# A change to a kernel

A Trainium2 kernel in Tile for eight cores. Each change is traced through the code before it is run; then its result is given, and at the end why.

## The inputs

From the reference program:

~~~python
kernel_name = 'mk_macaron_d1_jaxref_r4_257eb4'
_drawn_inputs = setup_float32
def setup_float32(seed: int=0):
    np.random.seed(seed)
    _w = jnp.asarray
    def _L0_attn_setup():
        import jax, jax.numpy as jnp
        import numpy as np
        MASK_VAL = -1000000000.0
        D_MODEL = 256
        N_HEADS = 16
        key = jax.random.key(0)
        ks = jax.random.split(key, 7)
        b, n, d = (2, 512, D_MODEL)
        def xavier(k, shape):
            fan_in, fan_out = (shape[1], shape[0])
            lim = float(np.sqrt(6.0 / (fan_in + fan_out)))
            return jax.random.uniform(k, shape, jnp.float32, -lim, lim)
        return {'x': jax.random.normal(ks[0], (b, n, d), jnp.float32), 'Wq': xavier(ks[1], (d, d)), 'bq': jnp.zeros((d,), jnp.float32), 'Wkv': xavier(ks[2], (2 * d, d)), 'bkv': jnp.zeros((2 * d,), jnp.float32), 'Wo': xavier(ks[3], (d, d)), 'bo': jnp.zeros((d,), jnp.float32)}
    _L0_attn_in = _L0_attn_setup()
    def _L0_ffn_setup():
        import jax, jax.numpy as jnp
        import numpy as np
        CAPACITY_FACTOR = 1.25
        key = jax.random.key(0)
        ks = jax.random.split(key, 6)
        B, S, H, E = (4, 1024, 256, 8)
        scale = 1.0 / np.sqrt(H)
        return {'tokens': jax.random.normal(ks[0], (B, S, H), dtype=jnp.float32), 'gate_w': jax.random.normal(ks[1], (E, H), dtype=jnp.float32) * scale, 'w1': jax.random.normal(ks[2], (E, H, H), dtype=jnp.float32) * scale, 'b1': jax.random.normal(ks[3], (E, H), dtype=jnp.float32) * 0.01, 'w2': jax.random.normal(ks[4], (E, H, H), dtype=jnp.float32) * scale, 'b2': jax.random.normal(ks[5], (E, H), dtype=jnp.float32) * 0.01}
    _L0_ffn_in = _L0_ffn_setup()
    _d = {'L0_attn_x': _L0_attn_in['x'], 'L0_attn_Wq': _L0_attn_in['Wq'], 'L0_attn_bq': _L0_attn_in['bq'], 'L0_attn_Wkv': _L0_attn_in['Wkv'], 'L0_attn_bkv': _L0_attn_in['bkv'], 'L0_attn_Wo': _L0_attn_in['Wo'], 'L0_attn_bo': _L0_attn_in['bo'], 'L0_ffn_gate_w': _L0_ffn_in['gate_w'], 'L0_ffn_w1': _L0_ffn_in['w1'], 'L0_ffn_b1': _L0_ffn_in['b1'], 'L0_ffn_w2': _L0_ffn_in['w2'], 'L0_ffn_b2': _L0_ffn_in['b2']}
    _x0 = _d['L0_attn_x']
    _d['L0_attn_x'] = jax.random.normal(jax.random.fold_in(jax.random.key(0), 1), (8, 1024, 256), dtype=_x0.dtype)
    del _x0
    return _d
def setup_float32(seed=0):
    import zlib
    import numpy as np
    out = dict(_drawn_inputs(seed))
    spreads = {'L0_attn_bq': (0.0, 0.8), 'L0_attn_bkv': (0.0, 0.1), 'L0_attn_bo': (0.0, 0.1)}
    factors = {}
    for name, (base, spread) in spreads.items():
        noise = np.random.default_rng([zlib.crc32(name.encode()), seed]).standard_normal(out[name].shape)
        drawn = base * np.exp(spread * noise) if base else spread * noise
        out[name] = jnp.asarray(drawn.astype(out[name].dtype))
    for name, factor in factors.items():
        out[name] = (out[name] * factor).astype(out[name].dtype)
    return out
def setup_inputs():
    return {k: jnp.asarray(v).astype(jnp.bfloat16) for k, v in setup_float32(0).items()}
~~~

## The kernel

This version passes the check below.

~~~python
from concourse import mybir, bass
from concourse.masks import make_identity
BF = mybir.dt.bfloat16
F32 = mybir.dt.float32
I32 = mybir.dt.int32
AF = mybir.ActivationFunctionType
ALU = mybir.AluOpType
AX = mybir.AxisListType
RANKS = [list(range(8))]
EPS = 1e-5
CAP = 1280.0
def input_shard_spec():
    return {"L0_attn_x": (("core_a", "core_b", "hbm"), None, None)}
class K:
    pass
CHUNKS = [[0], [1], [2, 3], [4, 5], [6, 7]]
CH = {t: (c, i) for c, ts in enumerate(CHUNKS) for i, t in enumerate(ts)}
def load_all(k):
    nc, c = k.nc, k.const
    ins = k.ins
    x = ins["L0_attn_x"]
    k.xs = [c.tile([128, len(ts), 256], BF, name=f"xs{i}") for i, ts in enumerate(CHUNKS)]
    k.wq = c.tile([128, 2, 256], BF, name="wq")
    k.wkv = c.tile([128, 4, 256], BF, name="wkv")
    k.wo = c.tile([128, 2, 256], BF, name="wo")
    k.gate = c.tile([8, 256], BF, name="gate")
    k.brow = c.tile([1, 4, 256], BF, name="brow")
    warm = c.tile([1, 2], F32, name="warm")
    nc.vector.memset(warm[:], 0.0)
    def ldx(i, eng):
        a, b = 128 * CHUNKS[i][0], 128 * CHUNKS[i][-1] + 128
        eng.dma_start(out=k.xs[i][:], in_=x[0, a:b, :].rearrange("(t p) d -> p t d", p=128))
    wkv = ins["L0_attn_Wkv"][:, :].rearrange("(o p) i -> p o i", p=128)
    ldx(0, nc.sync)
    nc.scalar.dma_start(out=k.wq[:], in_=ins["L0_attn_Wq"][:, :].rearrange("(o p) i -> p o i", p=128))
    nc.sync.dma_start(out=k.wkv[:, 0:2], in_=wkv[:, 0:2])
    k.bqkb = c.tile([128, 4], BF, name="bqkb")
    nc.scalar.dma_start(out=k.bqkb[:, 0:2], in_=ins["L0_attn_bq"][:].rearrange("(g p) -> p g", p=128))
    nc.scalar.dma_start(out=k.bqkb[:, 2:4], in_=ins["L0_attn_bkv"][0:256].rearrange("(g p) -> p g", p=128))
    nc.scalar.activation(warm[:], warm[:], AF.Exp)
    ldx(1, nc.sync)
    ldx(2, nc.sync)
    nc.sync.dma_start(out=k.wkv[:, 2:4], in_=wkv[:, 2:4])
def load_late(k, what):
    nc, ins = k.nc, k.ins
    if what in (3, 4):
        nc.vector.memset(k.xs[what][:, 0, 0:2], 0.0)
        a, b = 128 * CHUNKS[what][0], 128 * CHUNKS[what][-1] + 128
        nc.sync.dma_start(out=k.xs[what][:], in_=ins["L0_attn_x"][0, a:b, :].rearrange("(t p) d -> p t d", p=128))
        return
    nc.vector.memset(k.gate[:, 0:2], 0.0)
    nc.vector.memset(k.wo[:, 0, 0:2], 0.0)
    nc.vector.memset(k.brow[:, :, 0:2], 0.0)
    nc.sync.dma_start(out=k.gate[:], in_=ins["L0_ffn_gate_w"][:, :])
    nc.sync.dma_start(out=k.wo[:], in_=ins["L0_attn_Wo"][:, :].rearrange("(o p) i -> p o i", p=128))
    nc.sync.dma_start(out=k.brow[:, 2, :], in_=ins["L0_attn_bkv"][None, 256:512])
    nc.sync.dma_start(out=k.brow[:, 3, :], in_=ins["L0_attn_bo"][None, :])
def constants(k):
    nc, c = k.nc, k.const
    k.zer = c.tile([128, 512], BF, name="zer")
    nc.vector.memset(k.zer[:], 0.0)
    k.ident = c.tile([128, 128], BF, name="ident")
    make_identity(nc, k.ident[:])
    k.hsel = c.tile([128, 8], BF, name="hsel")
    nc.gpsimd.memset(k.hsel[:], 1.0)
    nc.gpsimd.affine_select(out=k.hsel[:], in_=k.hsel[:], compare_op=ALU.is_ge, fill=0.0, base=0, pattern=[[-16, 8]], channel_multiplier=1)
    nc.gpsimd.affine_select(out=k.hsel[:], in_=k.hsel[:], compare_op=ALU.is_ge, fill=0.0, base=15, pattern=[[16, 8]], channel_multiplier=-1)
    k.mhalf = c.tile([128, 2], F32, name="mhalf")
    nc.vector.memset(k.mhalf[:], -0.5)
    k.ones = c.tile([128, 128], BF, name="ones")
    nc.vector.memset(k.ones[:], 1.0)
    k.fail = c.tile([128, 1], BF, name="fail")
    nc.vector.memset(k.fail[:], 0.0)
    k.cm1 = c.tile([128, 8], F32, name="cm1")
    k.cm2 = c.tile([128, 8], F32, name="cm2")
    nc.vector.memset(k.cm1[:], 0.0)
    nc.vector.memset(k.cm2[:], 0.0)
    k.rstd = {}
    for i, ts in enumerate(CHUNKS):
        v = named(k, [128, len(ts), 24, 17], f"v{i}")
        nc.gpsimd.memset(v[:, :, :, 16], 1.0)
        vz = named(k, [128, len(ts), 8, 2, 17], f"vz{i}")
        nc.gpsimd.memset(vz[64:128, :, :, 0, :], 0.0)
        nc.gpsimd.memset(vz[0:64, :, :, 1, :], 0.0)
    k.l1s = c.tile([128, 8, 8], F32, name="l1s")
    for n, w in (("wqT", 256), ("wkT", 256), ("wvT", 256), ("woT", 264), ("wgl", 8)):
        setattr(k, n, c.tile([128, 2, w], BF, name=n))
def masks(k):
    nc, c = k.nc, k.const
    k.mask = c.tile([128, 192], BF, name="mask")
    nc.gpsimd.memset(k.mask[:], 1.0)
    for (p0, c0) in ((0, 0), (64, 0), (64, 64), (0, 128)):
        nc.gpsimd.affine_select(out=k.mask[p0:p0 + 64, c0:c0 + 64], in_=k.mask[p0:p0 + 64, c0:c0 + 64],
                                compare_op=ALU.is_ge, fill=0.0, base=0, pattern=[[1, 64]], channel_multiplier=-1)
def bias_cols(k):
    nc, c = k.nc, k.const
    k.bqk = c.tile([128, 4], F32, name="bqk")
    nc.gpsimd.tensor_copy(k.bqk[:], k.bqkb[:])
    k.hsel2 = c.tile([128, 8], BF, name="hsel2")
    nc.gpsimd.tensor_scalar(out=k.hsel2[:], in0=k.hsel[:], scalar1=10.25, scalar2=None, op0=ALU.mult)
def block_mask(k):
    nc, c = k.nc, k.const
    k.bm = c.tile([128, 8, 128], BF, name="bm")
    nc.vector.tensor_copy(k.bm[:], k.hsel[:].unsqueeze(2).to_broadcast([128, 8, 128]))
def named(k, shape, name):
    if name not in k.names:
        k.names[name] = k.const.tile(shape, BF, name=name)
    return k.names[name]
def psA(k, shape=(128, 512), dtype=F32):
    return k.pA.tile(list(shape), dtype, name="A", tag="A")
def psS(k, shape=(128, 2, 512), dtype=F32):
    return k.pS.tile(list(shape), dtype, name="S", tag="S")
def weights_qk(k, which):
    nc = k.nc
    src, dst = ((k.wq, k.wqT), (k.wkv, k.wkT))[which]
    ps = psA(k, (128, 1024), BF)
    for db in range(2):
        for ob in range(2):
            nc.tensor.transpose(ps[:, db * 256 + ob * 128: db * 256 + ob * 128 + 128], src[:, ob, db * 128:db * 128 + 128], k.ident[:])
    nc.scalar.copy(dst[:].rearrange("p d o -> p (d o)"), ps[:, 0:512])
def weights_v(k):
    nc = k.nc
    ps = psA(k, (128, 1024), BF)
    for db in range(2):
        for ob in range(2):
            nc.tensor.transpose(ps[:, db * 256 + ob * 128: db * 256 + ob * 128 + 128],
                                k.wkv[:, 2 + ob, db * 128:db * 128 + 128], k.ident[:])
    nc.scalar.copy(k.wvT[:], ps[:, 0:512].rearrange("p (d o) -> p d o", d=2))
def weights_rest(k):
    nc, c = k.nc, k.const
    gf = c.tile([8, 256], F32, name="gf")
    gm = c.tile([8, 1], F32, name="gm")
    nc.vector.tensor_reduce(out=gm[:], in_=k.gate[:], op=ALU.add, axis=AX.X)
    nc.vector.tensor_scalar(out=gm[:], in0=gm[:], scalar1=1.0 / 256.0, scalar2=None, op0=ALU.mult)
    nc.vector.tensor_scalar(out=gf[:], in0=k.gate[:], scalar1=gm[:, 0:1], scalar2=None, op0=ALU.subtract)
    ghl = c.tile([8, 2, 256], BF, name="ghl")
    nc.vector.tensor_copy(ghl[:, 0, :], gf[:])
    nc.vector.tensor_sub(ghl[:, 1, :], gf[:], ghl[:, 0, :])
    pg = psA(k, (128, 1024), BF)
    for i in range(2):
        for db in range(2):
            nc.tensor.transpose(pg[:, (i * 2 + db) * 8:(i * 2 + db) * 8 + 8], ghl[:, i, db * 128:db * 128 + 128], k.ident[0:8, 0:8])
    k.gT = c.tile([128, 2, 2, 8], BF, name="gT")
    nc.vector.tensor_copy(k.gT[:].rearrange("p a b e -> p (a b e)"), pg[:, 0:32])
def weights_out(k):
    nc, c = k.nc, k.const
    ps = psA(k, (128, 1024), BF)
    for fb in range(2):
        for ob in range(2):
            nc.tensor.transpose(ps[:, fb * 256 + ob * 128: fb * 256 + ob * 128 + 128],
                                k.wo[:, ob, fb * 128:fb * 128 + 128], k.ident[:])
    nc.vector.tensor_copy(k.woT[:, :, 0:256], ps[:, 0:512].rearrange("p (f o) -> p f o", f=2))
    pw = psA(k)
    for fb in range(2):
        n = 0
        for ob in range(2):
            for i in range(2):
                nc.tensor.matmul(pw[:, fb * 8:fb * 8 + 8], k.wo[:, ob, fb * 128:fb * 128 + 128], k.gT[:, i, ob, :],
                                 start=(n == 0), stop=(n == 3))
                n += 1
    for i in range(2):
        for b in range(2):
            nc.tensor.matmul(pw[:, 16 + i * 2 + b:17 + i * 2 + b], k.brow[:, 2 + i, b * 128:b * 128 + 128], k.ones[0:1, 0:1],
                             start=True, stop=True)
    wgf = c.tile([128, 2, 8], F32, name="wgf")
    bcol = c.tile([128, 4], BF, name="bcol")
    nc.vector.tensor_copy(wgf[:].rearrange("p a e -> p (a e)"), pw[:, 0:16])
    nc.vector.tensor_copy(bcol[:], pw[:, 16:20])
    nc.vector.tensor_copy(k.woT[:, :, 256:264], wgf[:])
    nc.vector.tensor_sub(k.wgl[:], wgf[:], k.woT[:, :, 256:264])
    pc = psA(k)
    nc.tensor.matmul(pc[0:1, 0:256], k.ones[0:1, 0:1], k.brow[:, 3, :], start=True, stop=False)
    nc.tensor.matmul(pc[0:1, 256:264], bcol[:, 2:3], k.gT[:, 0, 0, :], start=False, stop=False)
    nc.tensor.matmul(pc[0:1, 256:264], bcol[:, 3:4], k.gT[:, 0, 1, :], start=False, stop=False)
    nc.tensor.matmul(pc[0:1, 256:264], bcol[:, 2:3], k.gT[:, 1, 0, :], start=False, stop=False)
    nc.tensor.matmul(pc[0:1, 256:264], bcol[:, 3:4], k.gT[:, 1, 1, :], start=False, stop=False)
    for fb in range(2):
        nc.tensor.matmul(pc[0:1, 256:264], bcol[:, fb:fb + 1], k.wgl[:, fb, :], start=False, stop=False)
        nc.tensor.matmul(pc[0:1, 0:264], bcol[:, fb:fb + 1], k.woT[:, fb, :], start=False, stop=(fb == 1))
    cf = c.tile([1, 264], F32, name="cf")
    k.crow = c.tile([1, 2, 264], BF, name="crow")
    nc.vector.tensor_copy(cf[:], pc[0:1, 0:264])
    nc.vector.tensor_copy(k.crow[:, 0, :], cf[:])
    nc.vector.tensor_sub(k.crow[:, 1, :], cf[:], k.crow[:, 0, :])
    pb = psA(k)
    nc.tensor.matmul(pb[:, 0:264], k.ones[0:1, :], k.crow[:, 0, :], start=True, stop=False)
    nc.tensor.matmul(pb[:, 0:264], k.ones[0:1, :], k.crow[:, 1, :], start=False, stop=True)
    k.cb = c.tile([128, 264], F32, name="cb")
    nc.vector.tensor_copy(k.cb[:], pb[:, 0:264])
def ln_stats(k, c):
    nc, w = k.nc, k.work
    n = len(CHUNKS[c])
    xs = k.xs[c]
    t0 = CHUNKS[c][0]
    mv = k.const.tile([128, n, 2], F32, name=f"mv{c}")
    ve = k.const.tile([128, n], F32, name=f"ve{c}")
    for t in range(n):
        st = w.tile([128, 6], F32, name="st")
        nc.vector.bn_stats(out=st[:], in_=xs[:, t, :])
        nc.vector.bn_aggr(out=mv[:, t, :], in_=st[:])
    nc.vector.tensor_scalar(out=ve[:], in0=mv[:, :, 1], scalar1=EPS, scalar2=None, op0=ALU.add)
    rstd = k.const.tile([128, n], F32, name=f"rstd{c}")
    k.rstd[c] = rstd
    nc.gpsimd.tensor_tensor(out=rstd[:], in0=ve[:], in1=k.mhalf[:, 0:n], op=ALU.pow)
    k.mv[c], k.ve[c] = mv, ve
def ln_apply(k, c):
    nc = k.nc
    n = len(CHUNKS[c])
    t0 = CHUNKS[c][0]
    xs, mv = k.xs[c], k.mv[c]
    xn = k.const.tile([128, n, 256], BF, name=f"xn{c}")
    for t in range(n):
        nc.vector.tensor_scalar(out=xn[:, t, :], in0=xs[:, t, :], scalar1=mv[:, t, 0:1], scalar2=k.rstd[c][:, t:t + 1],
                                op0=ALU.subtract, op1=ALU.mult)
    k.xn[c] = xn
def xn_transpose(k, c, px):
    nc = k.nc
    n = len(CHUNKS[c])
    xn = k.xn[c]
    for t in range(n):
        for db in range(2):
            nc.tensor.transpose(px[:, db * 128 * n + t * 128:db * 128 * n + t * 128 + 128], xn[:, t, db * 128:db * 128 + 128], k.ident[:])
    xT = k.const.tile([128, 2, 128 * n], BF, name=f"xT{c}")
    nc.vector.tensor_copy(xT[:], px[:, 0:256 * n].rearrange("p (d n) -> p d n", d=2))
    k.xT[c] = xT
def qk_mm(k, c, which, ps):
    nc = k.nc
    m = 128 * len(CHUNKS[c])
    wT = (k.wqT, k.wkT)[which]
    for g in range(2):
        for db in range(2):
            nc.tensor.matmul(ps[:, g * m:g * m + m], wT[:, db, 128 * g:128 * g + 128], k.xT[c][:, db, :], start=(db == 0), stop=(db == 1))
def qk_evac(k, c, which, ps, act=False):
    nc = k.nc
    m = 128 * len(CHUNKS[c])
    dst = named(k, [128, 2, m], f"{'qk'[which]}T{c}")
    (k.qT, k.kT)[which][c] = dst
    if act:
        for g in range(2):
            nc.scalar.activation(dst[:, g, :], ps[:, g * m:g * m + m], AF.Identity, bias=k.bqk[:, 2 * which + g:2 * which + g + 1])
    else:
        nc.vector.tensor_tensor(out=dst[:], in0=ps[:, 0:2 * m].rearrange("p (g n) -> p g n", g=2),
                                in1=k.bqk[:, 2 * which:2 * which + 2].unsqueeze(2).to_broadcast([128, 2, m]), op=ALU.add)
def qk_part(k, c, which, ps, act=False):
    qk_mm(k, c, which, ps)
    qk_evac(k, c, which, ps, act)
def make_qb(k, c, mask):
    nc = k.nc
    for i, t in enumerate(CHUNKS[c]):
        qb = named(k, [128, 2, 8, 128], f"qB{t}")
        for g in range(2):
            nc.vector.tensor_tensor(out=qb[:, g], in0=k.qT[c][:, g, 128 * i:128 * i + 128].unsqueeze(1).to_broadcast([128, 8, 128]),
                                    in1=mask[:], op=ALU.mult)
        k.qB[t] = qb
def v_proj(k, c, act=False):
    nc = k.nc
    n = len(CHUNKS[c])
    xT = k.xT[c]
    v = named(k, [128, n, 24, 17], f"v{c}")
    k.v[c] = v
    wodd = k.wvT[:].rearrange("p d (q s j) -> p d q s j", s=2, j=16)
    for t in range(n):
        ps = psA(k)
        for db in range(2):
            nc.tensor.matmul(ps[:, 0:256], xT[:, db, t * 128:t * 128 + 128], k.wvT[:, db, :], start=(db == 0), stop=(db == 1))
        for half in range(2):
            src = t * 128 + 64 * (1 - half)
            for db in range(2):
                nc.tensor.matmul(ps[64 * half:64 * half + 64, 256:384], xT[:, db, src:src + 64], wodd[:, db, :, 1, :],
                                 start=(db == 0), stop=(db == 1))
        if act:
            nc.scalar.copy(v[:, t, :, 0:16], ps[:, 0:384].rearrange("p (h j) -> p h j", j=16))
        else:
            nc.vector.tensor_copy(v[:, t, :, 0:16], ps[:, 0:384].rearrange("p (h j) -> p h j", j=16))
    vz = named(k, [128, n, 8, 2, 17], f"vz{c}")
    k.vz[c] = vz
    nc.gpsimd.tensor_copy(vz[0:64, :, :, 0, :], v[0:64, :, 0:16:2, :])
    nc.gpsimd.tensor_copy(vz[64:128, :, :, 1, :], v[64:128, :, 16:24, :])
def gate1(k, c):
    nc, w = k.nc, k.work
    xT = k.xT[c]
    ps = psA(k)
    ts = CHUNKS[c]
    std = w.tile([128, 2], F32, name="std")
    nc.vector.tensor_mul(std[:, 0:len(ts)], k.ve[c][:], k.rstd[c][:])
    for t in range(len(ts)):
        m = 0
        for db in range(2):
            for i in range(2):
                nc.tensor.matmul(ps[:, 8 * t:8 * t + 8], xT[:, db, t * 128:t * 128 + 128], k.gT[:, i, db, :],
                                 start=(m == 0), stop=(m == 3))
                m += 1
    lg = w.tile([128, 2, 8], F32, name="lg")
    nc.vector.tensor_copy(lg[:, 0:len(ts)].rearrange("p t e -> p (t e)"), ps[:, 0:8 * len(ts)])
    for t in range(len(ts)):
        m8 = w.tile([128, 8], F32, name="m8")
        nc.vector.max(out=m8[:], in_=lg[:, t, :])
        nc.vector.scalar_tensor_tensor(out=k.cm1[:], in0=lg[:, t, :], scalar=m8[:, 1:2], in1=k.cm1[:], op0=ALU.is_ge, op1=ALU.add)
        nc.vector.tensor_scalar(out=k.l1s[:, ts[t], :], in0=lg[:, t, :], scalar1=std[:, t:t + 1], scalar2=None, op0=ALU.mult)
def keep_warm(k, n):
    for _ in range(n):
        k.nc.tensor.matmul(k.warm[:, 0, :], k.zer[:, 0:128], k.zer[:], start=True, stop=True)
def make_sets():
    sets = []
    for t in range(8):
        sets += [(t, "full", g, kt) for kt in range(t) for g in range(2)]
        sets += [(t, "diag", g, t) for g in range(2)]
    return sets
def emit_scores(k, *a):
    return scores_exp(k, *a, scores_mm(k, *a))
def scores_mm(k, t, kind, g, kt):
    nc = k.nc
    S = psS(k)
    c, i = CH[kt]
    ks = k.kT[c][:, g, 128 * i:128 * i + 128]
    if kind == "full":
        for b in range(2):
            nc.tensor.matmul(S[:, b, :], ks, k.qB[t][:, g, 4 * b:4 * b + 4].rearrange("p h n -> p (h n)"), start=True, stop=True)
        return S
    for step in range(4):
        for b in range(2):
            qv = k.qB[t][:, g, 4 * b:4 * b + 4].rearrange("p (a s) n -> p a s n", s=2)
            Sv = S[:, b, 0:384].rearrange("p (a n) -> p a n", a=2)
            if step == 0:
                nc.tensor.matmul(Sv[0:64, :, 0:128], ks[:, 0:64], qv[:, :, 0, :], start=True, stop=True)
            elif step == 1:
                nc.tensor.matmul(Sv[64:128, :, 64:128], ks[:, 64:128], qv[:, :, 0, 64:128], start=True, stop=True)
            elif step == 2:
                nc.tensor.matmul(Sv[0:64, :, 128:192], ks[:, 64:128], qv[:, :, 1, 64:128], start=True, stop=True)
            else:
                o = Sv[64:128].rearrange("p a (b n) -> p a b n", b=3)[:, :, 0:3:2, :]
                nc.tensor.matmul(o, ks[:, 0:64], qv[:, :, 1, :].rearrange("p a (b n) -> p a b n", b=2), start=True, stop=True)
    return S
def scores_exp(k, t, kind, g, kt, S):
    nc = k.nc
    P = k.pp.tile([128, 2, 512], BF, name="P", tag="P")
    if kind == "full":
        nc.scalar.activation(P[:], S[:], AF.Exp, scale=k.scale[CH[t][0]])
        return P
    nc.scalar.activation(P[:, :, 0:384], S[:, :, 0:384], AF.Exp, scale=k.scale[CH[t][0]])
    pv = P[:, :, 0:384].rearrange("p b (c n) -> p b c n", c=2)
    eng = nc.vector if t in (0, 1, 7) else nc.gpsimd
    eng.tensor_tensor(out=pv, in0=pv, in1=k.mask[:].unsqueeze(1).unsqueeze(1).to_broadcast([128, 2, 2, 192]), op=ALU.mult)
    return P
def get_acc(k, t):
    if t not in k.acc:
        a = psA(k)
        k.acc[t] = a
        k.nc.tensor.matmul(a[:, 0:272], k.zer[:, 0:128], k.zer[:, 0:272], start=True, stop=False, skip_group_check=True)
    return k.acc[t]
def emit_pv(k, t, kind, g, kt, P):
    nc = k.nc
    acc = get_acc(k, t)
    c, i = CH[kt]
    v = k.v[c][:, i]
    def mm(out, lhsT, rhs):
        nc.tensor.matmul(out, lhsT, rhs, start=False, stop=False, skip_group_check=True)
    if kind == "full":
        for j in range(8):
            h = 8 * g + j
            mm(acc[:, 17 * h:17 * h + 17], P[:, j // 4, 128 * (j % 4):128 * (j % 4) + 128], v[:, h, :])
    else:
        for j in range(4):
            q = 4 * g + j
            o = 192 * (j % 2)
            b = j // 2
            mm(acc[0:64, 34 * q:34 * q + 34], P[:, b, o:o + 64], k.vz[c][:, i, q].rearrange("p s j -> p (s j)"))
            mm(acc[64:128, 34 * q:34 * q + 17], P[:, b, o + 64:o + 128], v[:, 2 * q, :])
            mm(acc[64:128, 34 * q + 17:34 * q + 34], P[:, b, o + 128:o + 192], v[:, 16 + q, :])
def finish_norm(k, t, acc=None):
    nc, w = k.nc, k.work
    if acc is None:
        acc = k.acc.pop(t)
    av = acc[:, 0:272].rearrange("p (h j) -> p h j", h=16)
    rs = w.tile([128, 16], F32, name="rs")
    nc.vector.reciprocal(rs[:], av[:, :, 16])
    on = named(k, [128, 256], f"on{t}")
    nc.vector.tensor_tensor(out=on[:].rearrange("p (h j) -> p h j", h=16), in0=av[:, :, 0:16],
                            in1=rs[:].unsqueeze(2).to_broadcast([128, 16, 16]), op=ALU.mult)
    k.on[t] = on
def norm_mm(k, c, sq):
    nc = k.nc
    n = len(CHUNKS[c])
    ps = psA(k)
    for i in range(n):
        for which in range(2):
            for g in range(2):
                o = 32 * i + 16 * which + 8 * g
                nc.tensor.matmul(ps[:, o:o + 8], sq[:, which, g, 128 * i:128 * i + 128], (k.hsel, k.hsel2)[which][:], start=True, stop=True)
    return ps
def norm_finish(k, c, ps):
    nc, w = k.nc, k.work
    n = len(CHUNKS[c])
    mx = w.tile([128, 1], F32, name="mx")
    nc.vector.tensor_reduce(out=mx[:], in_=ps[:, 0:32 * n], op=ALU.max, axis=AX.X)
    nc.vector.scalar_tensor_tensor(out=k.fail[:], in0=mx[:], scalar=1024.0, in1=k.fail[:], op0=ALU.is_gt, op1=ALU.max)
    nc.tensor.matmul(ps[:, 64:65], k.ones[:], k.fail[:], start=True, stop=True)
    s = k.const.tile([128, 1], F32, name=f"scale{c}")
    nc.vector.tensor_scalar(out=s[:], in0=ps[:, 64:65], scalar1=0.0, scalar2=0.25 if c < 2 else 1.0, op0=ALU.is_le, op1=ALU.mult)
    if c < 2:
        k.scale[c] = s[:, 0:1]
    else:
        k.scale[c] = 0.25
        bmf = k.const.tile([128, 8, 128], BF, name="bmf", tag="bmf")
        nc.vector.tensor_scalar(out=bmf[:], in0=k.bm[:], scalar1=s[:, 0:1], scalar2=None, op0=ALU.mult)
        make_qb(k, c, bmf)
def norm_check(k, c, sq):
    norm_finish(k, c, norm_mm(k, c, sq))
def squares(k, c, eng):
    nc = k.nc
    sq = k.work.tile([128, 2, 2, 128 * len(CHUNKS[c])], BF, name="sq")
    for which, src in enumerate((k.qT[c], k.kT[c])):
        if eng == "act":
            nc.scalar.activation(sq[:, which], src[:], AF.Square)
        else:
            nc.gpsimd.tensor_tensor(out=sq[:, which], in0=src[:], in1=src[:], op=ALU.mult)
    return sq
def flag_exchange(k):
    nc, w, cc = k.nc, k.work, k.cc
    cat = w.tile([128, 16], BF, name="cat")
    nc.vector.scalar_tensor_tensor(out=cat[:, 0:8], in0=k.fail[:].to_broadcast([128, 8]), scalar=-32768.0, in1=k.cm1[:],
                                   op0=ALU.mult, op1=ALU.add)
    nc.vector.tensor_copy(cat[:, 8:16], k.cm2[:])
    ps = psA(k)
    nc.tensor.matmul(ps[:, 0:16], k.ones[:], cat[:], start=True, stop=True)
    mine = w.tile([128, 16], F32, name="mine")
    nc.vector.tensor_copy(mine[:], ps[:, 0:16])
    inc = cc.remote_dma_broadcast_einops(k.call[:], mine[:], remote_sem=cc.sems[8], repeat="R p f -> S p R f")
    cc.wait_inc(cc.sems[8], inc, acquire=[k.call[:]])
def flag_value(k):
    nc, w = k.nc, k.work
    k.tot = k.const.tile([1, 16], F32, name="tot")
    k.le = k.const.tile([1, 2, 8], I32, name="le")
    k.fi = k.const.tile([1, 4], I32, name="fi")
    nc.vector.tensor_reduce(out=k.tot[:], in_=k.call[0:1].rearrange("p r e -> p e r"), op=ALU.add, axis=AX.X)
    nc.vector.tensor_scalar(out=k.le[:].rearrange("p a e -> p (a e)"), in0=k.tot[:], scalar1=CAP, scalar2=None, op0=ALU.is_le)
    nc.vector.tensor_reduce(out=k.fi[:, 0:1], in_=k.le[:].rearrange("p a e -> p (a e)"), op=ALU.max, axis=AX.X)
    nc.vector.tensor_reduce(out=k.fi[:, 1:2], in_=k.le[:, 0, :], op=ALU.max, axis=AX.X)
    return nc.values_load(k.fi[0:1, 0:1], min_val=0, max_val=1)
def slow_path(k):
    nc, tc, ins = k.nc, k.tc, k.ins
    with tc.sbuf_pool(name="sc", bufs=1) as sc, tc.sbuf_pool(name="sw", bufs=2) as sw:
        k.sc, k.sw = sc, sw
        k.identf = sc.tile([128, 128], F32, name="identf")
        nc.vector.tensor_copy(k.identf[:], k.ident[:])
        k.negm = sc.tile([128, 128], F32, name="negm")
        nc.gpsimd.memset(k.negm[:], 0.0)
        nc.gpsimd.affine_select(out=k.negm[:], in_=k.negm[:], compare_op=ALU.is_ge, fill=-4e9, base=0, pattern=[[-1, 128]],
                                channel_multiplier=1)
        slow_weights(k)
        x0 = sc.tile([128, 8, 256], F32, name="x0")
        for t in range(8):
            nc.vector.tensor_copy(x0[:, t, :], k.xo[t][:, 0:256])
        hard = nc.values_load(k.fi[0:1, 1:2], min_val=0, max_val=1)
        with tc.If(hard > 0):
            for t in range(8):
                c, i = CH[t]
                nc.vector.tensor_copy(x0[:, t, :], k.xs[c][:, i, :])
            slow_moe(k, x0, 0)
            slow_attention(k, x0)
        slow_moe(k, x0, 1)
        xf = sc.tile([128, 8 * 256], BF, name="xf")
        nc.vector.tensor_copy(xf[:], x0[:].rearrange("p t d -> p (t d)"))
        with tc.collective(replica_groups=RANKS, shared_outs=[b[:] for b in k.ball], sems=8) as cc:
            for t in range(8):
                ball = k.ball[t]
                inc = cc.remote_dma_broadcast_einops(ball[:], xf[:, 256 * t:256 * t + 256], remote_sem=cc.sems[t],
                                                     repeat="R p f -> S p R f")
                cc.wait_inc(cc.sems[t], inc, acquire=[ball[:]])
                nc.sync.dma_start(out=k.out[:, t * 128:t * 128 + 128, :].rearrange("r p d -> p r d"), in_=ball[:])
def slow_weights(k):
    nc, sc, sw, ins = k.nc, k.sc, k.sw, k.ins
    pg = psA(k, (128, 1024), BF)
    for db in range(2):
        nc.tensor.transpose(pg[:, 8 * db:8 * db + 8], k.gate[:, db * 128:db * 128 + 128], k.ident[0:8, 0:8])
    k.gTf = sc.tile([128, 2, 8], F32, name="gTf")
    nc.vector.tensor_copy(k.gTf[:].rearrange("p a e -> p (a e)"), pg[:, 0:16])
    b1 = sc.tile([8, 256], BF, name="b1")
    nc.sync.dma_start(out=b1[:], in_=ins["L0_ffn_b1"][:, :])
    pb = psA(k, (128, 1024), BF)
    for fb in range(2):
        nc.tensor.transpose(pb[:, 8 * fb:8 * fb + 8], b1[:, fb * 128:fb * 128 + 128], k.ident[0:8, 0:8])
    k.b1T = sc.tile([128, 2, 8], F32, name="b1T")
    nc.vector.tensor_copy(k.b1T[:].rearrange("p a e -> p (a e)"), pb[:, 0:16])
def expert_weights(k, e):
    nc, sw = k.nc, k.sw
    wT = sw.tile([128, 2, 2, 256], BF, name="wT")
    for layer, name in enumerate(("L0_ffn_w1", "L0_ffn_w2")):
        raw = sw.tile([128, 2, 256], BF, name="raw")
        nc.sync.dma_start(out=raw[:], in_=k.ins[name][e].rearrange("(o p) i -> p o i", p=128))
        ps = psA(k, (128, 1024), BF)
        for ib in range(2):
            for ob in range(2):
                nc.tensor.transpose(ps[:, ib * 256 + ob * 128:ib * 256 + ob * 128 + 128], raw[:, ob, ib * 128:ib * 128 + 128], k.ident[:])
        nc.vector.tensor_copy(wT[:, layer], ps[:, 0:512].rearrange("p (i o) -> p i o", i=2))
    return wT
def slow_ln(k, x, name, f32):
    nc, sc, sw = k.nc, k.sc, k.sw
    xTb = sc.tile([128, 2, 1024], BF, name=f"xTb{name}", tag="xTb")
    xTf = sc.tile([128, 2, 1024], F32, name="xTf", tag="xTf") if f32 else None
    for t in range(8):
        st = sw.tile([128, 6], F32, name="sst")
        mv = sw.tile([128, 2], F32, name="smv")
        rs = sw.tile([128, 2], F32, name="srs")
        xn = sw.tile([128, 256], F32, name="sxn")
        nc.vector.bn_stats(out=st[:], in_=x[:, t, :])
        nc.vector.bn_aggr(out=mv[:], in_=st[:])
        nc.vector.tensor_scalar(out=rs[:, 0:1], in0=mv[:, 1:2], scalar1=EPS, scalar2=None, op0=ALU.add)
        nc.gpsimd.tensor_tensor(out=rs[:, 1:2], in0=rs[:, 0:1], in1=k.mhalf[:, 0:1], op=ALU.pow)
        nc.vector.tensor_scalar(out=xn[:], in0=x[:, t, :], scalar1=mv[:, 0:1], scalar2=rs[:, 1:2], op0=ALU.subtract, op1=ALU.mult)
        ps = psA(k)
        for db in range(2):
            nc.tensor.transpose(ps[:, db * 128:db * 128 + 128], xn[:, db * 128:db * 128 + 128], k.identf[:])
        src = ps[:, 0:256].rearrange("p (d n) -> p d n", d=2)
        nc.vector.tensor_copy(xTb[:, :, t * 128:t * 128 + 128], src)
        if f32:
            nc.vector.tensor_copy(xTf[:, :, t * 128:t * 128 + 128], src)
    return xTb, xTf
def slow_moe(k, x, layer):
    nc, tc, sc, sw = k.nc, k.tc, k.sc, k.sw
    xTb, xTf = slow_ln(k, x, f"m{layer}", True)
    pr = sc.tile([128, 8, 8], F32, name=f"pr{layer}")
    cm = sc.tile([128, 8], F32, name=f"scm{layer}")
    nc.vector.memset(cm[:], 0.0)
    for t in range(8):
        ps = psA(k)
        for db in range(2):
            nc.tensor.matmul(ps[:, 0:8], xTf[:, db, t * 128:t * 128 + 128], k.gTf[:, db, :], start=(db == 0), stop=(db == 1))
        lg = sw.tile([128, 8], F32, name="slg")
        m8 = sw.tile([128, 8], F32, name="sm8")
        ex = sw.tile([128, 8], F32, name="sex")
        s = sw.tile([128, 4], F32, name="ssum")
        nc.vector.tensor_copy(lg[:], ps[:, 0:8])
        nc.vector.max(out=m8[:], in_=lg[:])
        nc.vector.tensor_scalar(out=s[:, 0:1], in0=m8[:, 0:1], scalar1=-1.0, scalar2=None, op0=ALU.mult)
        nc.scalar.activation(ex[:], lg[:], AF.Exp, bias=s[:, 0:1])
        nc.vector.tensor_reduce(out=s[:, 1:2], in_=ex[:], op=ALU.add, axis=AX.X)
        nc.vector.reciprocal(s[:, 2:3], s[:, 1:2])
        nc.vector.tensor_scalar(out=s[:, 3:4], in0=s[:, 2:3], scalar1=0.5, scalar2=None, op0=ALU.mult)
        top = sw.tile([128, 8], F32, name="stop")
        nc.vector.tensor_scalar(out=top[:], in0=lg[:], scalar1=m8[:, 1:2], scalar2=None, op0=ALU.is_ge)
        nc.vector.tensor_add(cm[:], cm[:], top[:])
        nc.vector.scalar_tensor_tensor(out=pr[:, t, :], in0=ex[:], scalar=s[:, 3:4], in1=top[:], op0=ALU.mult, op1=ALU.mult)
    cb = sw.tile([128, 8], BF, name="scb")
    nc.vector.tensor_copy(cb[:], cm[:])
    ps = psA(k)
    nc.tensor.matmul(ps[:, 0:8], k.ones[:], cb[:], start=True, stop=True)
    mine = sc.tile([128, 8], F32, name=f"mine{layer}")
    every = sc.tile([128, 8, 8], F32, name=f"every{layer}")
    nc.vector.tensor_copy(mine[:], ps[:, 0:8])
    with tc.collective(replica_groups=RANKS, shared_outs=[every[:]], sems=1) as cc:
        inc = cc.remote_dma_broadcast_einops(every[:], mine[:], remote_sem=cc.sems[0], repeat="R p f -> S p R f")
        cc.wait_inc(cc.sems[0], inc, acquire=[every[:]])
    keep = sc.tile([128, 8], F32, name=f"keep{layer}")
    nc.vector.tensor_reduce(out=keep[:], in_=every[:].rearrange("p r e -> p e r"), op=ALU.add, axis=AX.X)
    nc.vector.tensor_scalar(out=keep[:], in0=keep[:], scalar1=CAP, scalar2=None, op0=ALU.is_le)
    nc.vector.tensor_tensor(out=pr[:], in0=pr[:], in1=keep[:].unsqueeze(1).to_broadcast([128, 8, 8]), op=ALU.mult)
    kept = sc.tile([1, 8], I32, name=f"kept{layer}")
    nc.vector.tensor_copy(kept[:], keep[0:1, :])
    for e in range(8):
        on = nc.values_load(kept[0:1, e:e + 1], min_val=0, max_val=1)
        with tc.If(on > 0):
            slow_expert(k, x, xTb, pr, e)
def slow_expert(k, x, xTb, pr, e):
    nc, sw = k.nc, k.sw
    wT = expert_weights(k, e)
    b2 = sw.tile([1, 256], BF, name="b2")
    nc.sync.dma_start(out=b2[:], in_=k.ins["L0_ffn_b2"][e:e + 1, :])
    for half in range(2):
        hT = sw.tile([128, 2, 512], BF, name="hT")
        for fb in range(2):
            ps = psA(k)
            for db in range(2):
                nc.tensor.matmul(ps[:], wT[:, 0, db, fb * 128:fb * 128 + 128], xTb[:, db, half * 512:half * 512 + 512],
                                 start=(db == 0), stop=(db == 1))
            hb = sw.tile([128, 512], F32, name="hb")
            u = sw.tile([128, 512], F32, name="hu")
            nc.vector.tensor_scalar(out=hb[:], in0=ps[:], scalar1=k.b1T[:, fb, e:e + 1], scalar2=None, op0=ALU.add)
            nc.vector.tensor_scalar(out=u[:], in0=hb[:], scalar1=-1.0, scalar2=80.0, op0=ALU.mult, op1=ALU.min)
            nc.scalar.activation(u[:], u[:], AF.Exp)
            nc.vector.tensor_scalar(out=u[:], in0=u[:], scalar1=1.0, scalar2=None, op0=ALU.add)
            nc.vector.reciprocal(u[:], u[:])
            nc.vector.tensor_tensor(out=hT[:, fb, :], in0=hb[:], in1=u[:], op=ALU.mult)
        for i in range(4):
            t = 4 * half + i
            ps = psA(k)
            nc.tensor.matmul(ps[:, 0:256], k.ones[0:1, :], b2[:], start=True, stop=False)
            for fb in range(2):
                nc.tensor.matmul(ps[:, 0:256], hT[:, fb, i * 128:i * 128 + 128], wT[:, 1, fb, :], start=False, stop=(fb == 1))
            nc.vector.scalar_tensor_tensor(out=x[:, t, :], in0=ps[:, 0:256], scalar=pr[:, t, e:e + 1], in1=x[:, t, :],
                                           op0=ALU.mult, op1=ALU.add)
def slow_attention(k, x):
    nc, sc, sw = k.nc, k.sc, k.sw
    xTb, _ = slow_ln(k, x, "a", False)
    for c, ts in enumerate(CHUNKS):
        k.xT[c] = xTb[:, :, 128 * ts[0]:128 * ts[-1] + 128]
        qk_part(k, c, 0, psA(k))
        qk_part(k, c, 1, psA(k))
        make_qb(k, c, k.bm)
        v_proj(k, c)
    for t in range(8):
        acc = psA(k)
        n = 128 * t + 128
        for h in range(16):
            g, j = h // 8, h % 8
            S = psS(k)[:].rearrange("p b n -> p (b n)")
            for c, ts in enumerate(CHUNKS):
                if ts[0] > t:
                    break
                a, b = 128 * ts[0], 128 * min(ts[-1], t) + 128
                nc.tensor.matmul(S[:, a:b], k.qB[t][:, g, j, :], k.kT[c][:, g, 0:b - a], start=True, stop=True)
            sb = sw.tile([128, 1024], F32, name="sb")
            if t:
                nc.vector.tensor_copy(sb[:, 0:n - 128], S[:, 0:n - 128])
            nc.vector.tensor_tensor(out=sb[:, n - 128:n], in0=S[:, n - 128:n], in1=k.negm[:], op=ALU.add)
            m = sw.tile([128, 2], F32, name="smax")
            nc.vector.tensor_reduce(out=m[:, 0:1], in_=sb[:, 0:n], op=ALU.max, axis=AX.X)
            nc.vector.tensor_scalar(out=m[:, 1:2], in0=m[:, 0:1], scalar1=-0.25, scalar2=None, op0=ALU.mult)
            P = sw.tile([128, 1024], BF, name="sP")
            nc.scalar.activation(P[:, 0:n], sb[:, 0:n], AF.Exp, bias=m[:, 1:2], scale=0.25)
            pt = psA(k, (128, 1024), BF)
            for kt in range(t + 1):
                nc.tensor.transpose(pt[:, kt * 128:kt * 128 + 128], P[:, kt * 128:kt * 128 + 128], k.ident[:])
            pT = sw.tile([128, 1024], BF, name="sPT")
            nc.vector.tensor_copy(pT[:, 0:n], pt[:, 0:n])
            for kt in range(t + 1):
                c, i = CH[kt]
                nc.tensor.matmul(acc[:, 17 * h:17 * h + 17], pT[:, kt * 128:kt * 128 + 128], k.v[c][:, i, h, :],
                                 start=(kt == 0), stop=(kt == t))
        finish_norm(k, t, acc)
        finish_T(k, t)
        oT = k.oT.pop(t)
        pj = psA(k)
        for fb in range(2):
            nc.tensor.matmul(pj[:, 0:256], oT[:, fb, :], k.woT[:, fb, 0:256], start=(fb == 0), stop=(fb == 1))
        nc.vector.tensor_tensor(out=x[:, t, :], in0=pj[:, 0:256], in1=x[:, t, :], op=ALU.add)
        nc.vector.tensor_tensor(out=x[:, t, :], in0=k.cb[:, 0:256], in1=x[:, t, :], op=ALU.add)
def residual(k, t):
    c, i = CH[t]
    k.xcb[t] = k.work.tile([128, 256], F32, name="xcb")
    k.nc.gpsimd.tensor_tensor(out=k.xcb[t][:], in0=k.xs[c][:, i, :], in1=k.cb[:, 0:256], op=ALU.add)
    k.nc.gpsimd.tensor_tensor(out=k.l1s[:, t, :], in0=k.l1s[:, t, :], in1=k.cb[:, 256:264], op=ALU.add)
def finish_T(k, t):
    nc, w = k.nc, k.work
    of = k.on.pop(t)
    pt = psA(k, (128, 1024), BF)
    for fb in range(2):
        nc.tensor.transpose(pt[:, fb * 128:fb * 128 + 128], of[:, fb * 128:fb * 128 + 128], k.ident[:])
    oT = w.tile([128, 2, 128], BF, name="oT")
    nc.vector.tensor_copy(oT[:].rearrange("p a n -> p (a n)"), pt[:, 0:256])
    k.oT[t] = oT
def finish_out(k, t):
    nc, w = k.nc, k.work
    oT = k.oT.pop(t)
    pj = psA(k)
    nc.tensor.matmul(pj[:, 0:264], oT[:, 0, :], k.woT[:, 0, :], start=True, stop=False)
    for fb in range(2):
        nc.tensor.matmul(pj[:, 256:264], oT[:, fb, :], k.wgl[:, fb, :], start=False, stop=False, skip_group_check=True)
    nc.tensor.matmul(pj[:, 0:264], oT[:, 1, :], k.woT[:, 1, :], start=False, stop=True)
    xo = k.const.tile([128, 256], BF, name=f"xo{t}")
    nc.vector.tensor_tensor(out=xo[:], in0=pj[:, 0:256], in1=k.xcb[t][:], op=ALU.add)
    ball = k.ball[t]
    k.xo[t] = xo
    cc = k.cc
    inc = cc.remote_dma_broadcast_einops(ball[:], xo[:], remote_sem=cc.sems[t], repeat="R p f -> S p R f")
    cc.wait_inc(cc.sems[t], inc, acquire=[ball[:]])
    nc.sync.dma_start(out=k.out[:, t * 128:t * 128 + 128, :].rearrange("r p d -> p r d"), in_=ball[:])
    lg = w.tile([128, 8], F32, name="lg2")
    nc.vector.tensor_tensor(out=lg[:], in0=pj[:, 256:264], in1=k.l1s[:, t, :], op=ALU.add)
    m8 = w.tile([128, 8], F32, name="m8")
    nc.vector.max(out=m8[:], in_=lg[:])
    nc.vector.scalar_tensor_tensor(out=k.cm2[:], in0=lg[:], scalar=m8[:, 1:2], in1=k.cm2[:], op0=ALU.is_ge, op1=ALU.add)
    if t == 7:
        flag_exchange(k)
def attention(k):
    sets = make_sets()
    jobs = {}
    def at(i, f, *a, **kw):
        jobs.setdefault(i, []).append(lambda: f(*a, **kw))
    def project(c):
        ln_apply(k, c)
        xn_transpose(k, c, psA(k, (128, 1024), BF))
        qk_part(k, c, 0, psA(k))
        qk_part(k, c, 1, psA(k))
        norm_check(k, c, squares(k, c, "pool"))
    at(2, v_proj, k, 2)
    at(3, ln_stats, k, 3)
    at(5, project, 3)
    at(8, v_proj, k, 3)
    at(9, weights_rest, k)
    at(10, weights_out, k)
    at(12, ln_stats, k, 4)
    at(14, project, 4)
    at(16, v_proj, k, 4)
    for c in range(5):
        at(15 + 2 * c, gate1, k, c)
    LAG = 3
    for t in range(8):
        end = (t + 1) * (t + 2) - 1 + LAG
        out = max(end, 16 + 4 * t)
        at(end, finish_norm, k, t)
        at(out, residual, k, t)
        at(out, finish_T, k, t)
        at(out + 1, finish_out, k, t)
    pend = k.pend
    i = 0
    while i < len(sets) or any(j >= i for j in jobs):
        if i < len(sets):
            if i not in pend:
                pend[i] = emit_scores(k, *sets[i])
        if i - LAG in pend:
            emit_pv(k, *sets[i - LAG], pend.pop(i - LAG))
        for f in jobs.get(i, ()):
            f()
        i += 1
def kernel(tc, ins, outs):
    nc = tc.nc
    k = K()
    k.nc, k.tc, k.ins, k.out = nc, tc, ins, outs[0]
    k.names, k.xo, k.mv, k.vz = {}, {}, {}, {}
    k.qB, k.kT, k.acc, k.xT, k.xn, k.ve, k.v, k.on, k.oT, k.qT, k.scale, k.xcb = [{} for _ in range(12)]
    ET = mybir.EngineType
    with tc.sbuf_pool(name="const", bufs=1) as k.const, tc.sbuf_pool(name="work", bufs=3) as k.work, \
            tc.psum_pool(name="pS", bufs=3) as k.pS, tc.psum_pool(name="pA", bufs=2) as k.pA:
        load_all(k)
        k.ball = [k.const.tile([128, 8, 256], BF, name=f"ball{t}") for t in range(8)]
        k.call = k.const.tile([128, 8, 16], F32, name="call")
        with tc.sbuf_pool(name="pp", bufs=8) as k.pp, \
                tc.collective(replica_groups=RANKS, shared_outs=[b[:] for b in k.ball] + [k.call[:]], sems=9) as k.cc:
            sets = make_sets()
            k.pend = {}
            with tc.manual_schedule(engines={ET.PE, ET.Activation, ET.DVE, ET.Pool}):
                constants(k)
                A = lambda: psA(k, (128, 1024), BF)
                emit = lambda i: k.pend.__setitem__(i, emit_scores(k, *sets[i]))
                k.warm = psS(k)
                keep_warm(k, 5)
                ln_stats(k, 0)
                ln_stats(k, 1)
                weights_qk(k, 0)
                weights_qk(k, 1)
                bias_cols(k)
                keep_warm(k, 2)
                masks(k)
                ln_apply(k, 0)
                block_mask(k)
                xn_transpose(k, 0, A())
                keep_warm(k, 1)
                q0, k0 = psA(k), psS(k)[:, 0, :]
                qk_mm(k, 0, 0, q0)
                qk_mm(k, 0, 1, k0)
                ln_apply(k, 1)
                qk_evac(k, 0, 0, q0)
                qk_evac(k, 0, 1, k0, act=True)
                xn_transpose(k, 1, A())
                make_qb(k, 0, k.bm)
                weights_v(k)
                sq0 = squares(k, 0, "act")
                q1, k1 = psS(k)[:, 0, :], psA(k)
                qk_mm(k, 1, 0, q1)
                qk_mm(k, 1, 1, k1)
                n0 = norm_mm(k, 0, sq0)
                qk_evac(k, 1, 1, k1, act=True)
                S0 = scores_mm(k, *sets[0])
                qk_evac(k, 1, 0, q1)
                ln_stats(k, 2)
                norm_finish(k, 0, n0)
                make_qb(k, 1, k.bm)
                ln_apply(k, 2)
                sq1 = squares(k, 1, "act")
                k.pend[0] = scores_exp(k, *sets[0], S0)
                emit(1)
                n1 = norm_mm(k, 1, sq1)
                norm_finish(k, 1, n1)
                xn_transpose(k, 2, A())
                emit(2)
                keep_warm(k, 1)
                emit(3)
                q2, k2 = psA(k), psA(k)
                qk_mm(k, 2, 0, q2)
                qk_mm(k, 2, 1, k2)
                qk_evac(k, 2, 0, q2, act=True)
                qk_evac(k, 2, 1, k2, act=True)
                emit(4)
                sq2 = squares(k, 2, "act")
                v_proj(k, 0)
                n2 = norm_mm(k, 2, sq2)
                emit(5)
                load_late(k, 3)
                v_proj(k, 1)
                norm_finish(k, 2, n2)
                load_late(k, 4)
                load_late(k, "rest")
            attention(k)
            flag = flag_value(k)
        with tc.If(flag > 0):
            slow_path(k)
~~~

## The check

Each version is built for the chip and then run in the instruction-level simulator with its race detector on. The run must end, and the outputs must be finite and agree with the reference within bounds. A version can fail by a data race, a semaphore race, a deadlock, NaN or inf, wrong values, a read of memory that it has not written, or a refusal by the build. The simulator fills memory that was never written with NaN and refuses most reads of bytes that still belong to an earlier tile. Tile gives a tile its slot at its first write; tiles of one tag take their slots in the order in which the code first writes them, while other ready work may be reordered; a deadlock over slots is found when the kernel is built.

## Change 1, to the kernel above

~~~diff
--- before.py
+++ after.py
@@ -108,6 +108,8 @@
     return k.names[name]
 def psA(k, shape=(128, 512), dtype=F32):
     return k.pA.tile(list(shape), dtype, name="A", tag="A")
+def psC(k):
+    return k.pC.tile([128, 512], F32, name="C", tag="C")
 def psS(k, shape=(128, 2, 512), dtype=F32):
     return k.pS.tile(list(shape), dtype, name="S", tag="S")
 def weights_qk(k, which):
@@ -339,12 +341,11 @@
         return P
     nc.scalar.activation(P[:, :, 0:384], S[:, :, 0:384], AF.Exp, scale=k.scale[CH[t][0]])
     pv = P[:, :, 0:384].rearrange("p b (c n) -> p b c n", c=2)
-    eng = nc.vector if t in (0, 1, 7) else nc.gpsimd
-    eng.tensor_tensor(out=pv, in0=pv, in1=k.mask[:].unsqueeze(1).unsqueeze(1).to_broadcast([128, 2, 2, 192]), op=ALU.mult)
+    nc.vector.tensor_tensor(out=pv, in0=pv, in1=k.mask[:].unsqueeze(1).unsqueeze(1).to_broadcast([128, 2, 2, 192]), op=ALU.mult)
     return P
 def get_acc(k, t):
     if t not in k.acc:
-        a = psA(k)
+        a = psC(k)
         k.acc[t] = a
         k.nc.tensor.matmul(a[:, 0:272], k.zer[:, 0:128], k.zer[:, 0:272], start=True, stop=False, skip_group_check=True)
     return k.acc[t]
@@ -413,7 +414,7 @@
         if eng == "act":
             nc.scalar.activation(sq[:, which], src[:], AF.Square)
         else:
-            nc.gpsimd.tensor_tensor(out=sq[:, which], in0=src[:], in1=src[:], op=ALU.mult)
+            nc.vector.tensor_tensor(out=sq[:, which], in0=src[:], in1=src[:], op=ALU.mult)
     return sq
 def flag_exchange(k):
     nc, w, cc = k.nc, k.work, k.cc
@@ -599,7 +600,7 @@
         make_qb(k, c, k.bm)
         v_proj(k, c)
     for t in range(8):
-        acc = psA(k)
+        acc = psC(k)
         n = 128 * t + 128
         for h in range(16):
             g, j = h // 8, h % 8
@@ -682,7 +683,7 @@
         xn_transpose(k, c, psA(k, (128, 1024), BF))
         qk_part(k, c, 0, psA(k))
         qk_part(k, c, 1, psA(k))
-        norm_check(k, c, squares(k, c, "pool"))
+        norm_check(k, c, squares(k, c, "dve"))
     at(2, v_proj, k, 2)
     at(3, ln_stats, k, 3)
     at(5, project, 3)
@@ -721,7 +722,8 @@
     k.qB, k.kT, k.acc, k.xT, k.xn, k.ve, k.v, k.on, k.oT, k.qT, k.scale, k.xcb = [{} for _ in range(12)]
     ET = mybir.EngineType
     with tc.sbuf_pool(name="const", bufs=1) as k.const, tc.sbuf_pool(name="work", bufs=3) as k.work, \
-            tc.psum_pool(name="pS", bufs=3) as k.pS, tc.psum_pool(name="pA", bufs=2) as k.pA:
+            tc.psum_pool(name="pS", bufs=3) as k.pS, tc.psum_pool(name="pA", bufs=1) as k.pA, \
+            tc.psum_pool(name="pC", bufs=1) as k.pC:
         load_all(k)
         k.ball = [k.const.tile([128, 8, 256], BF, name=f"ball{t}") for t in range(8)]
         k.call = k.const.tile([128, 8, 16], F32, name="call")
@@ -787,8 +789,8 @@
                 n2 = norm_mm(k, 2, sq2)
                 emit(5)
                 load_late(k, 3)
+                norm_finish(k, 2, n2)
                 v_proj(k, 1)
-                norm_finish(k, 2, n2)
                 load_late(k, 4)
                 load_late(k, "rest")
             attention(k)
~~~

### Trace

1. Hunks, in order.
 - New `psC`: tag "C" in `k.pC`, [128, 512] F32, one bank.
 - `scores_exp`: the diagonal mask multiply always runs on `nc.vector`; it ran on gpsimd for t = 2..6.
 - `get_acc`: the accumulator comes from tag C instead of tag A.
 - `squares`: the branch other than "act" runs on `nc.vector`.
 - `slow_attention`: `acc` comes from tag C.
 - `project`: passes "dve" to `squares`.
 - `kernel`: `pA` goes from 2 bufs to 1, and `pC` is added with 1 buf.
 - Setup: `norm_finish(k, 2, n2)` moves before `v_proj(k, 1)`.

2. PSUM space. A tag S tile is 2*512*4 = 4096 bytes, 2 banks, and three of them take 6. Tag A is either [128,512] F32 or [128,1024] BF, 2048 bytes each, so 1 bank. Tag C is 1 bank. The total is 8, and the Trainium skill gives 8 banks of 2 KiB per partition. It fits exactly, as 6+2 did before.

3. Tag C with one slot. Can acc(t+1) be first written before acc(t) is freed in program order? Sets through t number (t+1)(t+2). The last set of t has index (t+1)(t+2)-1, and its `emit_pv` runs at i = (t+1)(t+2)+2. `at(end, finish_norm, k, t)` has `end` equal to the same i, and jobs follow `emit_pv`. The first `emit_pv` of t+1 is at i = (t+1)(t+2)+3. For t=0: the last pv is at i=4, `finish_norm` is at 4, acc(1) starts at 5. For t=3: 22, 22, 23. For t=7: 74, 74, none after. `finish_norm` reads `av` with the reciprocal and the multiply, both on DVE and both emitted before the next zeroing matmul. One slot suffices.

4. Tag A with one slot, setup. A wait is harmful if PE stalls on a tile whose last access follows, directly or through another engine, a later PE instruction. The manual schedule fixes the order on PE, Activation, DVE and Pool.
 - `weights_qk` 0 and 1: each is transposes and then `nc.scalar.copy`; sequential.
 - `xn_transpose(k, 0, A())`, then q0: the xT copy on DVE precedes.
 - q0, then `xn_transpose(k, 1, A())`: `qk_evac(k, 0, 0, q0)` precedes.
 - `weights_v`: waits for the xT1 copy, which precedes.
 - k1: waits for the scalar copy of wvT, which precedes.

5. k1 against n0. `n0 = norm_mm(k, 0, sq0)` is written before `qk_evac(k, 1, 1, k1, act=True)`. Two tag A tiles overlap in the text; is this a cycle? PE: `qk_mm(k, 1, 1, k1)`, then the n0 matmuls, which need k1 freed. ACT ahead of the evacuation: the wvT copy, then the two squares of `sq0`, which need qT0 and kT0. Those come from `qk_evac` of q0 and k0, fed by PE matmuls ahead of the stall. The evacuation itself needs k1's matmuls and `k.bqk` from Pool. Nothing on ACT needs a PE instruction at or after n0. PE stalls, ACT drains k1, the slot frees. No cycle.

6. n0 from `norm_mm` to `norm_finish`. `norm_finish` adds a PE matmul into `ps[:, 64:65]`, so no tag A first write may stand on PE between the two. Between them are `scores_mm` of set 0 (tag S), `qk_evac(k, 1, 0, q1)` and `ln_stats(k, 2)`. None takes tag A. n1 is finished immediately after it is made, and `xn_transpose(k, 2, A())` follows it.

7. q2 and k2. `q2, k2 = psA(k), psA(k)` only names them; the first writes are at `qk_mm`. PE: q2's four matmuls, then k2's, which need q2 freed by `qk_evac(k, 2, 0, q2, act=True)`, written after both. ACT ahead of that: the two squares of `sq1`, which need qT1 and kT1, then the exps of sets 0 to 3. The exps need scores already issued on PE and `k.scale[0]`, `k.scale[1]`, which come from both `norm_finish` calls, whose PE matmuls are earlier too. Their P slots number 8 and only four are in use. So ACT reaches q2's evacuation without k2. This would fail only if the release had to come earlier in one global program order. The stated rule lets other ready work be reordered, and the per-engine order is kept. It closes under that rule, with some residual doubt.

8. n2 and the moved line. `v_proj(k, 0)` takes tag A after k2's evacuation, and its use of that tile ends with a DVE copy. Then n2 takes the slot, and `emit(5)` uses tag S. In the old order `v_proj(k, 1)` would put a tag A first write on PE ahead of n2's `ps[:, 64:65]` matmul: a true cycle with one slot. The diff moves `norm_finish` ahead, so n2 is read by the final `tensor_scalar` first and `v_proj(k, 1)` follows. The cycle is gone. Nothing in `norm_finish(k, 2, n2)` reads `k.v[1]`; it reads `k.bm`, `k.ones`, `k.fail` and qT2, all written earlier.

9. Tag A in `attention`.
 - `project`: transposes, copy; q matmuls, DVE evacuation; k matmuls, DVE evacuation; `squares`; `norm_mm`, `norm_finish`. One live at a time.
 - `v_proj`: one tile per t, evacuated before the next.
 - `weights_rest`: `pg` is copied to gT.
 - `weights_out`: `ps` is copied to woT before pw; pw is read into wgf and bcol before pc; pc is read into cf before pb; pb is read into cb. Disjoint.
 - `gate1`, `finish_T`: one tile each, copied out.
 - `finish_out`: pj is read for xo and then for lg; at t=7 `flag_exchange` takes its tile only after both reads. The second read needs `k.l1s` from Pool, with no later PE work in the chain.

10. Tag A on the slow path. `slow_ln` reads its tile into xTb and xTf before the next. `slow_expert` evacuates each ps. In `slow_attention`, pt is copied to pT before the next head, acc is in tag C, and `finish_T` and pj follow in turn. The 17-column groups of acc run one head after another, so a later start clears only bits of finished groups.

11. DVE mask multiply. Operands are P in SBUF and `k.mask` broadcast, the shape already used on DVE for t in 0, 1, 7. Both start at partition 0, so the different-quadrant hazard of the Trainium skill does not arise. DVE waits on ACT's exp, whose scores on PE wait only for earlier S releases; no loop back to later DVE work. The PV matmuls read P after the write by a tracked tile dependency.

12. DVE squares. `sq[:, which]` is [128, 2, m] BF from qT or kT, an elementwise multiply with no accumulation. The values serve only the bound of 1024 in the fail test, and both engines compute in fp32 and round to bf16. Both inputs are one tile, so one quadrant. The tag "sq" slots are read by `norm_mm` before reuse. Names: `k.pC` is bound in the `with` before any `psC` call.

13. Forecast. The riskiest access is the first matmul into k2 while q2 holds the only A slot; `qk_evac(k, 2, 0, q2, act=True)` on ACT depends on no later PE work and frees it. The one real cycle, n2 against `v_proj(k, 1)`, is removed by the moved line. No race or value change was found, so the version should pass, the main doubt being a stricter slot order in the builder.

Verdict before the run: it passes the check (chance of passing: 86 in 100).

### Result

The version passed the check.

## Why change 1 passed

A near version deadlocked:

~~~text
concourse.bass_interp.DeadlockException: Deadlock detected!
Tile A_453 (needed by I-454, InstMatmult from kernel.py::267) is waiting for a slot of tag 'A' (without tag= or offset=, a tile's tag is its name) of pool 'pA' (bufs=1); all of that tag's slots are held by A_430.
Tile C_680 (needed by I-681, InstMatmult from kernel.py::350) is waiting for a slot of tag 'C' (without tag= or offset=, a tile's tag is its name) of pool 'pC' (bufs=1); all of that tag's slots are held by C_546.
[cut]
~~~

From that version to this one:

~~~diff
--- before.py
+++ after.py
@@ -790,6 +790,6 @@
                 emit(5)
                 load_late(k, 3)
+                norm_finish(k, 2, n2)
                 v_proj(k, 1)
-                norm_finish(k, 2, n2)
                 load_late(k, 4)
                 load_late(k, "rest")
~~~

Tag A now has one slot, and PE runs in written order inside `tc.manual_schedule`. A tile of tag A that still needs a PE instruction must therefore have that instruction written before the next tile's first PE write. The tile that breaks this most easily is `n2 = norm_mm(k, 2, sq2)`: `norm_finish` issues one more matmul, `nc.tensor.matmul(ps[:, 64:65], k.ones[:], k.fail[:], ...)`, and then reads it with `tensor_scalar`.

Here `norm_finish(k, 2, n2)` stands before `v_proj(k, 1)`. Only `emit(5)`, on tag S, and `load_late(k, 3)`, which takes no PSUM, lie between n2's creation and its end.

The near version differs only in that order. There `v_proj(k, 1)` calls `psA(k)` first, so its matmul waits for n2's slot, while n2's last matmul stands behind it on PE. The message fits: A_453, needed by an InstMatmult, waits while A_430 holds tag A's only slot. That A_430 is n2 and A_453 belongs to `v_proj(k, 1)` is likely; the message prints no variable names. The wait of C_680 on C_546 is likely a consequence.

The rule comes from the code's schedule and `bufs=1`, and the message shows it.

On a chip. No chip run of this version is shown, and a pass in the simulator leaves that open.

The trace in hindsight. Step 8 decided it: it named the cycle of n2 against `v_proj(k, 1)` and the moved line that removes it, and the near version's run bears it out. Steps 3, 5 and 7 recount correctly: acc(3) is finished at i = 22 and acc(4) starts at 23; k1 and q2 are drained by ACT without a later PE instruction. Step 7's residual doubt about a stricter slot order is settled by the pass, for the checker. Step 2's 6+1+1 = 8 banks holds. Some lists are incomplete, without effect on the verdict; among them, step 6 leaves out `qk_evac(k, 1, 1, k1, act=True)`, which also stands between n0's making and its finish but opens no tag A tile, and step 11's "wait only for earlier S releases" leaves out the qB and kT tiles that the scores read and the PE work queued ahead of them, all written earlier. No step rested on left-out lines. The slow path of step 10 runs only if the flag is set; whether the check's inputs set it is not shown.

To carry over. When a PSUM tag is cut to one slot under a manual schedule, check each tile that receives a second matmul after its first read, and confirm that no other tile of that tag is first written on PE between its first write and that matmul.
